# A change to a kernel

A Trainium2 kernel in raw Bass. Each change is traced through the code before it is run; then its result is given, and at the end why.

## The inputs

From the reference program:

~~~python
kernel_name = 'mk_perceiver_d4_seqx_r4_58e76d'
~~~

The reference program's inputs, by name, type and shape:

~~~text
x: float32 [8, 64, 256]
ctx_1024: float32 [8, 1601, 256]
mask_BxS2_bf1: bool [8, 1601]
mask_1x1xSxS2_fk1: float32 [1, 1, 64, 1601]
mask_BxSxS2_ff0: float32 [8, 64, 1601]
L0_xattn_ln_x_g: float32 [256]
L0_xattn_ln_x_b: float32 [256]
L0_xattn_ln_l_g: float32 [256]
L0_xattn_ln_l_b: float32 [256]
L0_xattn_qn_g: float32 [64]
L0_xattn_kn_g: float32 [64]
L0_xattn_Wq: float32 [256, 1024]
L0_xattn_Wkv: float32 [256, 2048]
L0_xattn_Wout: float32 [1024, 256]
L0_xattn_bout: float32 [256]
L0_attn_Wq: float32 [256, 256]
L0_attn_bq: float32 [256]
L0_attn_Wk: float32 [256, 256]
L0_attn_bk: float32 [256]
L0_attn_Wv: float32 [256, 256]
L0_attn_bv: float32 [256]
L0_attn_Wo: float32 [256, 256]
L0_attn_bo: float32 [256]
L0_ffn_Wr: float32 [256, 8]
L0_ffn_br: float32 [8]
L0_ffn_W1: float32 [8, 256, 256]
L0_ffn_b1: float32 [8, 256]
L0_ffn_W2: float32 [8, 256, 256]
L0_ffn_b2: float32 [8, 256]
L1_xattn_wq: float32 [256, 256]
L1_xattn_bq: float32 [256]
L1_xattn_wk: float32 [256, 256]
L1_xattn_bk: float32 [256]
L1_xattn_wv: float32 [256, 256]
L1_xattn_bv: float32 [256]
L1_xattn_wo: float32 [256, 256]
L1_xattn_bo: float32 [256]
L1_attn_ln_g: float32 [256]
L1_attn_ln_b: float32 [256]
L1_attn_f_in_w: float32 [1024, 256]
L1_attn_f_conv_w: float32 [512, 4]
L1_attn_f_conv_b: float32 [512]
L1_attn_f_xproj_w: float32 [96, 512]
L1_attn_f_dt_w: float32 [512, 64]
L1_attn_f_dt_b: float32 [512]
L1_attn_f_Alog: float32 [512, 16]
L1_attn_f_D: float32 [512]
L1_attn_f_out_w: float32 [256, 512]
L1_attn_b_in_w: float32 [1024, 256]
L1_attn_b_conv_w: float32 [512, 4]
L1_attn_b_conv_b: float32 [512]
L1_attn_b_xproj_w: float32 [96, 512]
L1_attn_b_dt_w: float32 [512, 64]
L1_attn_b_dt_b: float32 [512]
L1_attn_b_Alog: float32 [512, 16]
L1_attn_b_D: float32 [512]
L1_attn_b_out_w: float32 [256, 512]
L1_ffn_gate_w: float32 [8, 256]
L1_ffn_gate_b: float32 [8]
L1_ffn_w1: float32 [8, 256, 1024]
L1_ffn_b1: float32 [8, 1024]
L1_ffn_w3: float32 [8, 256, 1024]
L1_ffn_b3: float32 [8, 1024]
L1_ffn_w2: float32 [8, 512, 256]
L1_ffn_b2: float32 [8, 256]
L1_ffn_sw1: float32 [256, 1024]
L1_ffn_sb1: float32 [1024]
L1_ffn_sw3: float32 [256, 1024]
L1_ffn_sb3: float32 [1024]
L1_ffn_sw2: float32 [512, 256]
L1_ffn_sb2: float32 [256]
L2_xattn_Wq: float32 [256, 256]
L2_xattn_Wk: float32 [256, 256]
L2_xattn_Wv: float32 [256, 256]
L2_attn_in_proj_w: float32 [512, 256]
L2_attn_conv_w: float32 [256, 4]
L2_attn_conv_b: float32 [256]
L2_attn_x_proj_w: float32 [33, 256]
L2_attn_A_log: float32 [256, 16]
L2_attn_D_param: float32 [256]
L2_attn_out_proj_w: float32 [256, 256]
L2_ffn_Wr: float32 [256, 8]
L2_ffn_br: float32 [8]
L2_ffn_W1: float32 [8, 256, 1024]
L2_ffn_b1: float32 [8, 1024]
L2_ffn_W2: float32 [8, 1024, 256]
L2_ffn_b2: float32 [8, 256]
L3_xattn_Wq: float32 [256, 256]
L3_xattn_bq: float32 [256]
L3_xattn_Wk: float32 [256, 256]
L3_xattn_bk: float32 [256]
L3_xattn_Wv: float32 [256, 256]
L3_xattn_bv: float32 [256]
L3_xattn_Wp: float32 [256, 256]
L3_xattn_bp: float32 [256]
L3_attn_Wq: float32 [256, 256]
L3_attn_Wk: float32 [256, 64]
L3_attn_Wv: float32 [256, 64]
L3_attn_Wo: float32 [256, 256]
L3_ffn_W_qkv: float32 [256, 768]
L3_ffn_b_qkv: float32 [768]
L3_ffn_W_gate: float32 [256, 8]
L3_ffn_b_gate: float32 [8]
L3_ffn_W_experts: float32 [8, 256, 256]
L3_ffn_b_experts: float32 [8, 256]
~~~

## The kernel

This version passes the check below. Parts that the changes do not touch are left out, as marked.

~~~python
from contextlib import ExitStack, contextmanager
import numpy as np
import concourse.bass as bass
from concourse import mybir
P = 128
B, S, D = 8, 64, 256
N = B * S
NT = N // P
KT = D // P
CTX = 1601
CT = -(-CTX // P)
CLAST = CTX - (CT - 1) * P
# ... lines 13 to 33 left out
        self.eng, self.sem, self.n, self.i = eng, sem, 0, None
# ... lines 35 to 53 left out
def take_wait(L, n=0):
    L.nc.vector.memset(L.unused[:, n:n + 1], 0.0)
class Layer:
    def __init__(self, nc, ctx, aps):
        self.nc, self.aps = nc, aps
        def sb(name, shape, dt=F32):
            return ctx.enter_context(nc.sbuf_tensor(name, shape, dt))
        self.x = sb("x_tok", [P, NT, D])
        self.z = sb("z_tok", [P, NT, D])
        self.zT = sb("z_feat", [P, KT, N])
# ... lines 64 to 69 left out
        self.weights = [sb("weights_a", [P, WCOLS[0]]), sb("weights_b", [P, WCOLS[1]])]
# ... lines 71 to 77 left out
        def sem(n):
            return ctx.enter_context(nc.semaphore(n))
        self.routed_layers = 0
        self.ctx_ahead_loaded = sem("ctx_ahead_loaded")
# ... lines 82 to 87 stand in the diff
C_IDENT, C_FLIP, C_FOLD, C_HEADS, C_PAIR, C_HALF, C_CAUSAL, C_IOTA = 0, 128, 256, 320, 328, 360, 362, 426
C_NONHEAD, C_BLK64, C_BLK16 = 434, 434, 562
C_ALIBI = 690
C_PARITY = 690 + 16 * S
# ... lines 92 to 131 left out
def norm_vector(L, dve, chain, ln_stats_ready, rstd_ready, z_ready, z=None):
# ... lines 133 to 141 left out
    for h in range(2):
# ... lines 143 to 146 left out
        last.then_inc(z_ready, 1)
def norm_scalar(L, act, ln_stats_ready, rstd_ready, twice=False):
    nc = L.nc
    for h in range(2):
        rstd = L.rstd[:, 2 * h:2 * h + 2]
        act.wait_ge(ln_stats_ready, h + 1)
        nc.scalar.activation(rstd, L.mv[:, 2 * h:2 * h + 2, 1], ACT.Ln, scale=1.0 + EPS if twice else 1.0,
                             bias=L.eps[:, 1:2] if twice else L.eps[:, 0:1]).then_inc(rstd_ready, 1)
        act.wait_ge(rstd_ready, 2 * h + 1)
        nc.scalar.activation(rstd, rstd, ACT.Exp, scale=-0.5).then_inc(rstd_ready, 1)
def keep_busy(L, bank, n, cols=512):
    for _ in range(n):
        L.nc.tensor.matmul(bank[:, 0:cols], L.ident, L.const[:, 0:cols], start=True, stop=True)
def turn_tensor(L, pe, wide, zT_turned, z_ready, z=None):
    nc = L.nc
    z = z or L.z
    for h in range(2):
        pe.wait_ge(z_ready, h + 1)
        for k in range(KT):
            for t in (2 * h, 2 * h + 1):
                c = k * 2 * P + (t % 2) * P
                last = nc.tensor.transpose(wide[:, h, c:c + P], z[:, t, k * P:(k + 1) * P], L.ident)
        last.then_inc(zT_turned, 1)
def turned_half(wide, h):
    return wide[:, h, :].rearrange("p (k n) -> p k n", k=KT)
def self_attention(L, nc, name, w, off, scale, bias_cols, mask, turn_out, w_ready):
    with ExitStack() as ctx:
        def sb(n, shape, dt=F32):
            return ctx.enter_context(nc.sbuf_tensor(name + n, shape, dt))
        def sem(n):
            s = ctx.enter_context(nc.semaphore(name + n))
            sems.append(s)
            return s
        sems = []
        ps = ctx.enter_context(nc.psum_tensor(name + "banks", [P, 8, 512], F32))
        wq, wk, wv, wo = (w[:, o:o + KT * D].rearrange("p (k n) -> p k n", k=KT) for o in off)
        bq, bk, bv, bo = bias_cols or (None, None, None, None)
        qd = sb("q_of_head", [P, KT, B, 2, S])
        kT = sb("kT", [P, KT, N])
# ... lines 186 to 197 left out
        z_ready = sem("z_ready")
        hs_ready = sem("head_scale_ready")
        zT_turned = sem("zT_turned")
        zT_ready = sem("zT_ready")
# ... lines 202 to 226 left out
        with nc.Block() as block:
# ... lines 228 to 231 left out
            def _(dve):
# ... lines 233 to 241 left out
                dve.wait_ge(zT_turned, 2)
                nc.vector.tensor_copy(L.zT[:, :, N // 2:N], turned_half(ps, 1)).then_inc(zT_ready, 1)
# ... lines 244 to 258 left out
                else:
                    nc.vector.tensor_copy(kT[:, 1, :], ps[:, 7, :]).then_inc(qk_dve, 1)
# ... lines 261 to 310 left out
            def _(act):
                norm_scalar(L, act, ln_stats_ready, rstd_ready)
                act.wait_ge(zT_turned, 1)
                nc.scalar.activation(L.zT[:, :, 0:N // 2], turned_half(ps, 0), ACT.Copy).then_inc(zT_ready, 1)
# ... lines 315 to 327 left out
                if bk is not None:
                    nc.scalar.activation(kT[:, 0, :], ps[:, 5, :], ACT.Identity,
                                         bias=w[:, bk:bk + 1]).then_inc(qk_act, 1)
                else:
                    nc.scalar.activation(kT[:, 0, :], ps[:, 5, :], ACT.Copy).then_inc(qk_act, 1)
# ... lines 333 to 362 left out
            def _(pe):
# ... lines 364 to 367 left out
                pe.wait_ge(zT_ready, 2)
# ... lines 369 to 442 left out
def attention_and_experts(L, nc, w, w_ready, at):
    name, scale = "L3_ffn_", HD ** -0.5
    with ExitStack() as ctx:
        def sb(n, shape, dt=F32):
            return ctx.enter_context(nc.sbuf_tensor(name + n, shape, dt))
        def sem(n):
            s = ctx.enter_context(nc.semaphore(name + n))
            sems.append(s)
            return s
        sems = []
        ps = ctx.enter_context(nc.psum_tensor(name + "banks", [P, 8, 512], F32))
        wq, wk, wv = (w[:, at[n]:at[n] + KT * D].rearrange("p (k n) -> p k n", k=KT) for n in ("Wq", "Wk", "Wv"))
        wr = w[:, at["Wr"]:at["Wr"] + KT * E].rearrange("p (k n) -> p k n", k=KT)
        bq, bk, bv = (at[n] for n in ("bq", "bk", "bv"))
# ... lines 457 to 467 left out
        kT = sb("kT", [P, KT, N])
# ... lines 469 to 480 left out
        z_ready = sem("z_ready")
        hs_ready = sem("head_scale_ready")
        zT_turned = sem("zT_turned")
        zT_ready = sem("zT_ready")
# ... lines 485 to 522 left out
        with nc.Block() as block:
# ... lines 524 to 530 left out
            def _(dve):
# ... lines 532 to 539 left out
                dve.wait_ge(zT_turned, 2)
                nc.vector.tensor_copy(L.zT[:, :, N // 2:N], turned_half(ps, 1)).then_inc(zT_ready, 1)
# ... lines 542 to 553 left out
                nc.vector.tensor_scalar(kT[:, 1, :], ps[:, 7, :], w[:, bk + 1:bk + 2], None, ALU.add).then_inc(qk_dve, 1)
# ... lines 555 to 614 left out
            def _(act):
                norm_scalar(L, act, ln_stats_ready, rstd_ready)
                act.wait_ge(zT_turned, 1)
                nc.scalar.activation(L.zT[:, :, 0:N // 2], turned_half(ps, 0), ACT.Copy).then_inc(zT_ready, 1)
# ... lines 619 to 629 left out
                nc.scalar.activation(kT[:, 0, :], ps[:, 5, :], ACT.Identity, bias=w[:, bk:bk + 1]).then_inc(qk_act, 1)
# ... lines 631 to 674 left out
            def _(pe):
# ... lines 676 to 679 left out
                pe.wait_ge(zT_ready, 2)
# ... lines 681 to 697 left out
                def scores(half_n, k):
                    for t in (2 * half_n, 2 * half_n + 1):
                        for b in range(2):
                            tok = t * P + b * S
                            for j in range(4):
                                c = (t % 2) * 256 + (k * 2 + b) * S
                                last = nc.tensor.matmul(ps[:, j, c:c + S],
                                                        qd[32 * j:32 * j + 32, k, 2 * t + b, :, :].rearrange("p h s -> p (h s)"),
                                                        kT[32 * j:32 * j + 32, k, tok:tok + S], start=True, stop=True)
                    return last
                def expert(e):
# ... lines 709 to 711 left out
                    for t in range(NT):
                        for k in range(KT):
                            last = nc.tensor.matmul(y_view(e)[:, t, :], L.zT[:, k, t * P:(t + 1) * P],
# ... lines 715 to 781 left out
def load_l2_ahead(L, sp, part):
    if part < 2:
        sp.dma_start(L.ctx_ahead[part], L.aps["ctx_feat"][part].rearrange("(k p) n -> p k n", p=P)
                     ).then_inc(L.ctx_ahead_loaded, 16)
# ... lines 786 to 791 stand in the diff
CHUNKS = [(c, min(512, CTX - c)) for c in range(0, CTX, 512)]
def load_ctx_tok(sp, dst, src, sem):
    full = (CT - 1) * P
    sp.dma_start(dst[:, 0:CT - 1, :], src[0:full, :].rearrange("(t p) d -> p t d", p=P)).then_inc(sem, 16)
    sp.dma_start(dst[0:CLAST, CT - 1, :], src[full:CTX, :]).then_inc(sem, 16)
def tile_rows(t):
    return CLAST if t == CT - 1 else P
def l2_xattn(L, nc, w, w_ready, at):
    name = "L2_xattn_"
    PAIRS = B // 2
    RING = 4
    FEAT = 4
    HALVES = [(0, 7), (7, CT)]
    GROUPS = [(0, 4), (4, 4), (8, 4), (12, 1)]
    with ExitStack() as ctx:
        sems = []
        def sb(n, shape, dt=F32):
            return ctx.enter_context(nc.sbuf_tensor(name + n, shape, dt))
        def sem(n):
            s = ctx.enter_context(nc.semaphore(name + n))
            sems.append(s)
            return s
        ps = ctx.enter_context(nc.psum_tensor(name + "banks", [P, 8, 512], F32))
        wq, wk, wv = (w[:, at[n]:at[n] + KT * D].rearrange("p (k n) -> p k n", k=KT) for n in ("Wq", "Wk", "Wv"))
        qT = L.z[:, :, :].rearrange("p t d -> p (t d)").rearrange("p (k n) -> p k n", k=KT)
        oT = L.zT
        q2T = sb("q_by_Wk", [P, KT, N])
        cT = L.ctx_ahead + [sb("ctx_feat_%d" % n, [P, KT, CTX]) for n in range(2, FEAT)]
        ck = [sb("ctx_tok_%d" % n, [P, CT, D]) for n in range(RING)]
        mk = [L.mask_ahead, sb("mask_1", [P, CTX])]
        sc = sb("scores", [P, CTX])
        mx = sb("max", [P, len(CHUNKS)])
# ... lines 824 to 831 left out
        z_ready = sem("z_ready")
        zT_turned = sem("zT_turned")
        zT_ready = sem("zT_ready")
        q_projected = sem("q_projected")
# ... lines 836 to 838 left out
        mask_loaded = [sem("mask_loaded_%d" % n) for n in range(2)]
# ... lines 840 to 850 left out
        with nc.Block() as block:
            @block.sync
            def _(sp):
                def load_feat(b):
                    if b >= FEAT:
                        sp.wait_ge(scored, (b - FEAT) // 2 + 1)
                    sp.dma_start(cT[b % FEAT][:, :, :], L.aps["ctx_feat"][b].rearrange("(k p) n -> p k n", p=P)
                                 ).then_inc(cT_loaded[b % FEAT], 16)
                def load_tok(u):
                    for h, (a, c) in enumerate(HALVES):
                        for j in range(2):
# ... lines 862 to 864 left out
                            sp.dma_start(ck[b % RING][:, a:c, :], L.aps["ctx_tok_by_row"][b, :, a:c, :]
                                         ).then_inc(ck_loaded[b % RING][h], 16)
                def load_mask(u):
                    if u >= 2:
                        sp.wait_ge(s_taken, u - 1)
                    for j in range(2):
                        sp.dma_start(mk[u % 2][j * S:(j + 1) * S, :], L.aps["mask_BSS2"][2 * u + j]
                                     ).then_inc(mask_loaded[u % 2], 16)
# ... lines 873 to 880 left out
            def _(dve):
                chain = Chain(dve, dve_chain)
                norm_vector(L, dve, chain, ln_stats_ready, rstd_ready, z_ready)
                dve.wait_ge(zT_turned, 2)
                nc.vector.tensor_copy(L.zT[:, :, N // 2:N], turned_half(ps, 1)).then_inc(zT_ready, 1)
                def scores_taken(u):
                    if u == 0:
                        dve.wait_ge(L.ctx_ahead_loaded, 64)
                    else:
                        dve.wait_ge(mask_loaded[u % 2], 32 * ((u - 1) // 2) + 32)
# ... lines 891 to 921 left out
            def _(act):
                nc.scalar.preload_act_table_set("natural_log_exp_and_others")
                norm_scalar(L, act, ln_stats_ready, rstd_ready)
                act.wait_ge(zT_turned, 1)
                nc.scalar.activation(L.zT[:, :, 0:N // 2], turned_half(ps, 0), ACT.Copy).then_inc(zT_ready, 1)
                for m in range(KT):
                    act.wait_ge(q_projected, m + 1)
                    nc.scalar.activation(qT[:, m, :], ps[:, 2 + m, :], ACT.Copy).then_inc(q_ready, 1)
                for m in range(KT):
                    act.wait_ge(q_projected, KT + m + 1)
# ... lines 932 to 950 left out
            def _(pe):
# ... lines 952 to 955 left out
                pe.wait_ge(zT_ready, 2)
                for n, (wt, src, bank) in enumerate(((wq, L.zT, 2), (wk, qT, 0))):
                    pe.wait_ge(q_ready, 2 * n)
                    for m in range(KT):
# ... lines 960 to 962 left out
                        last.then_inc(q_projected, 1)
# ... lines 964 to 1034 left out
def l0_xattn(L, nc, w, w_ready, at):
    name = "L0_xattn_"
    INNER, DH = 1024, 64
# ... lines 1038 to 1056 left out
    with ExitStack() as ctx:
        sems = []
        def sb(n, shape, dt=F32):
            return ctx.enter_context(nc.sbuf_tensor(name + n, shape, dt))
        def sem(n):
            s = ctx.enter_context(nc.semaphore(name + n))
            sems.append(s)
            return s
        wide, bS, bO, bT = psum4(nc, ctx, name)
        wq, wk, wv = (w[:, at[n]:at[n] + KT * INNER].rearrange("p (k n) -> p k n", k=KT) for n in ("Wq", "Wk", "Wv"))
# ... lines 1067 to 1100 left out
        z_ready = sem("z_ready")
        zT_turned = sem("zT_turned")
        zT_ready = sem("zT_ready")
# ... lines 1104 to 1106 left out
        q_projected = sem("q_projected")
# ... lines 1108 to 1112 left out
        ctx_loaded = [sem("ctx_loaded_%d" % n) for n in range(2)]
        mask_loaded = sem("mask_loaded")
# ... lines 1115 to 1167 left out
        with nc.Block() as block:
            @block.sync
            def _(sp):
                near = (TILES - 1) * P
                def load_ctx(b):
# ... lines 1173 to 1178 left out
                    sp.dma_start(xn[b % 2][:, 0:TILES - 1, 0:D], far).then_inc(ctx_loaded[b % 2], 16)
                    sp.dma_start(xn[b % 2][0:NEAR, TILES - 1, 0:D], rows[near:CTX, :]).then_inc(ctx_loaded[b % 2], 16)
                def load_feat(b):
# ... lines 1182 to 1185 left out
                    sp.dma_start(xnT[b % 2][:, :, SCORES:CTX + 1], feat[:, :, FIRST:CTX]).then_inc(feat_loaded[b % 2], 16)
# ... lines 1187 to 1200 left out
                def load_mask(b):
                    if b >= 1:
                        sp.wait_ge(mask_ready, 2 * b)
                    for c, n in enumerate((FIRST, CTX - FIRST)):
                        row = L.aps["mask_BS2"][b:b + 1, c * FIRST:c * FIRST + n]
                        sp.dma_start(mrow8[c * S:(c + 1) * S, 0:n], row.broadcast_to([S, n])).then_inc(mask_loaded, 16)
# ... lines 1207 to 1244 left out
            def _(dve):
                chain = Chain(dve, dve_chain)
                def ctx_stats(b, tiles):
                    if tiles[0] == 0:
                        dve.wait_ge(ctx_loaded[b % 2], 32 * (b // 2) + 32)
# ... lines 1250 to 1281 left out
                dve.wait_ge(zT_turned, 2)
                for k in range(KT):
                    nc.vector.tensor_scalar(L.zT[:, k, N // 2:N], turned_half(wide, 1)[:, k, :],
                                            w[:, at["ln_l_gc"] + k:at["ln_l_gc"] + k + 1],
                                            w[:, at["ln_l_bc"] + k:at["ln_l_bc"] + k + 1], ALU.mult, ALU.add
                                            ).then_inc(zT_ready, 1)
# ... lines 1288 to 1443 left out
            def _(pool):
# ... lines 1445 to 1453 left out
                def mask_row(b):
                    if b:
                        pool.wait_ge(xn_ready, 3 * b + 3)
                    pool.wait_ge(mask_loaded, 32 * b + 32)
# ... lines 1458 to 1493 left out
            def _(act):
# ... lines 1495 to 1497 left out
                act.wait_ge(zT_turned, 1)
                for k in range(KT):
                    nc.scalar.activation(L.zT[:, k, 0:N // 2], turned_half(wide, 0)[:, k, :], ACT.Identity,
                                         scale=w[:, at["ln_l_gc"] + k:at["ln_l_gc"] + k + 1],
                                         bias=w[:, at["ln_l_bc"] + k:at["ln_l_bc"] + k + 1]).then_inc(zT_ready, 1)
# ... lines 1503 to 1514 left out
                def keys_turned(k, x):
# ... lines 1516 to 1518 left out
                    nc.scalar.activation(xnT[0][:, k, a:a + n * P], bT[:, 0, 0:n * P], ACT.Identity,
                                         scale=w[:, at["ln_x_gc"] + k:at["ln_x_gc"] + k + 1],
                                         bias=w[:, at["ln_x_bc"] + k:at["ln_x_bc"] + k + 1]).then_inc(xT_act, 1)
                for p in range(NQ):
                    act.wait_ge(q_projected, p + 1)
# ... lines 1524 to 1534 left out
                nc.scalar.activation(xnT[0][:, :, CTX + 1:KC], L.zT[:, :, 0:S - 1], ACT.Copy).then_inc(xT_act, 1)
# ... lines 1536 to 1606 left out
            def _(pe):
                pe.wait_ge(L.const_loaded, 16)
                turn_tensor(L, pe, wide, zT_turned, z_ready)
                pe.wait_ge(zT_ready, 4)
                pe.wait_ge(L.wq_loaded, 16)
                def project_q(p):
# ... lines 1613 to 1617 left out
                    last.then_inc(q_projected, 1)
# ... lines 1619 to 1734 left out
                def apply_v(s):
                    p = s % NQ
                    pe.wait_ge(ohT_ready, s + 1)
                    for k in range(KT):
                        for j in range(4):
                            c = 2 * p * DH + 32 * j
                            h = j // 2
                            last = nc.tensor.matmul(bO[32 * j:32 * (j + 1), 256:256 + S], wv[:, k, c:c + 32],
# ... lines 1743 to 1747 left out
                for s in range(STEPS + 2):
                    b, p = divmod(s, NQ)
# ... lines 1750 to 1786 left out
def l1_xattn(L, nc, w, w_ready, at):
    name = "L1_xattn_"
    QUADS = B * KT
    KU, VU = KT * len(CHUNKS), -(-CT // 2)
    UNITS = KU + VU
    SPARE_BANKS = (4, 6, 7)
    RING = 5
    TILE_ORDER = [CT - 1, *range(CT - 1)]
# ... lines 1795 to 1800 stand in the diff
            return ctx.enter_context(nc.sbuf_tensor(name + n, shape, dt))
        def sem(n):
            s = ctx.enter_context(nc.semaphore(name + n))
            sems.append(s)
            return s
# ... lines 1806 to 1812 stand in the diff
        qd = sb("q_of_head", [P, KT, B, 2, S])
        hs = sb("head_scale", [P, 2])
        hb = sb("head_bias", [P, KT, 2])
        sc = sb("scores", [P, 4, CTX])
        mx = sb("max", [P, 4, len(CHUNKS)])
# ... lines 1818 to 1830 left out
        z_ready = sem("z_ready")
        zT_turned = sem("zT_turned")
        zT_ready = sem("zT_ready")
        hs_ready = sem("head_scale_ready")
        q_projected = sem("q_projected")
        q_act = sem("q_act_ready")
        q_dve = sem("q_dve_ready")
        mask_loaded = sem("mask_loaded")
        ctx_loaded = [sem("ctx_loaded_%d" % n) for n in range(2)]
        unit_projected = sem("unit_projected")
        unit_ready = sem("unit_ready")
# ... lines 1842 to 1846 left out
        turned = sem("probs_turned")
        pT_ready = sem("probsT_ready")
        weighed = sem("weighed")
        att_ready = sem("att_ready")
# ... lines 1851 to 1856 stand in the diff
                return range(b * UNITS + KU, (b + 1) * UNITS)
            return range((b + 1) * UNITS, (b + 1) * UNITS + KU) if b + 1 < B else range(0)
        uses = [("unit", i) for i in range(KU)]
        for s in range(QUADS + 1):
            if s >= 1:
                uses += [("turn", CT * (s - 1) + n) for n in range(CT)]
            if s < QUADS:
                uses += [("unit", i) for i in units_of(s)]
        bank_of = {use: SPARE_BANKS[n % 3] for n, use in enumerate(uses)}
        bank_user_before = {use: uses[n - 3] for n, use in enumerate(uses) if n >= 3}
        def unit(i):
            b, u = divmod(i, UNITS)
            return b, u, bank_of["unit", i]
# ... lines 1870 to 1883 stand in the diff
                chain = Chain(dve, dve_chain)
                norm_vector(L, dve, chain, ln_stats_ready, rstd_ready, z_ready)
                dve.wait_ge(w_ready[0], w_ready[1])
                chain(nc.vector.tensor_scalar(hs[:, :], L.parity, HD ** -0.5, None, ALU.mult))
# ... lines 1888 to 1890 left out
                dve.wait_ge(zT_turned, 2)
                nc.vector.tensor_copy(L.zT[:, :, N // 2:N], turned_half(ps, 1)).then_inc(zT_ready, 1)
                dve.wait_ge(mask_loaded, 32)
                chain(nc.vector.tensor_scalar(mk[:, :], mk[:, :], -1e9, None, ALU.mult))
                dve.wait_ge(q_projected, 2)
# ... lines 1896 to 1898 left out
                def unit_taken(i):
                    b, u, bank = unit(i)
                    dve.wait_ge(unit_projected, i + 1)
                    if u < KU:
                        m, c = divmod(u, len(CHUNKS))
                        a, n = CHUNKS[c]
                        nc.vector.tensor_scalar(kT[:, m, a:a + n], ps[:, bank, 0:n], w[:, at["bk"] + m:at["bk"] + m + 1],
                                                None, ALU.add).then_inc(unit_ready, 1)
                    else:
                        v = u - KU
                        n = min(2, CT - 2 * v)
                        r = tile_rows(2 * v)
                        nc.vector.tensor_copy(V[0:r, 2 * v:2 * v + n, :],
                                              ps[0:r, bank, 0:n * D].rearrange("p (a n) -> p a n", n=D)).then_inc(unit_ready, 1)
                def scores_taken(s):
                    for i, c in enumerate(CHUNK_ORDER):
                        a, n = CHUNKS[c]
                        dve.wait_ge(scored, 4 * s + i + 1)
                        take_wait(L)
                        for j in range(4):
                            nc.vector.tensor_tensor_reduce(sc[:, j, a:a + n], ps[:, j, 0:n], mk[:, a:a + n], 1.0, -3.0e38,
# ... lines 1920 to 1930 left out
                def attended(s):
                    b, g = divmod(s, KT)
                    dve.wait_ge(weighed, CT * (s + 1))
                    chain(nc.vector.tensor_copy(rs_of[:, :], ps[:, 5, P:2 * P]))
                    chain(nc.vector.tensor_tensor(out[:, :, :].rearrange("p h s -> p (h s)"), ps[:, 5, 0:P], rs_of[:, :],
                                                  ALU.mult))
                    chain(nc.vector.tensor_scalar(even[:, :], out[:, 0, :], L.parity[:, 0:1],
                                                  w[:, at["bv"] + g:at["bv"] + g + 1], ALU.mult, ALU.add))
# ... lines 1939 to 1950 stand in the diff
                    if s >= 1:
                        attended(s - 1)
                    if s < QUADS:
                        units = units_of(s)
                        for n, i in enumerate(units):
                            unit_taken(i)
                            if n == 5:
                                inverse_sums(s)
                        if not units:
                            inverse_sums(s)
                for half in range(2):
                    dve.wait_ge(projected, half + 1)
                    nc.vector.tensor_tensor(L.x[:, 2 * half:2 * half + 2, :], L.x[:, 2 * half:2 * half + 2, :],
                                            ps[:, half, :].rearrange("p (b n) -> p b n", n=D), ALU.add)
            @block.scalar
# ... lines 1966 to 1978 stand in the diff
                        r = tile_rows(t)
                        act.wait_ge(turned, i + 1)
                        if i >= RING:
                            act.wait_ge(weighed, i - RING + 1)
                        nc.scalar.activation(pT[0:r, i % RING, :, :],
                                             ps[0:r, bank_of["turn", i], :].rearrange("p (a n) -> p a n", n=P), ACT.Copy).then_inc(pT_ready, 1)
                def exponentials(s):
# ... lines 1986 to 1988 left out
                    for j in range(4):
                        nc.scalar.activation(sc[:, j, :], sc[:, j, :], ACT.Exp, bias=nm[:, j:j + 1],
                                             accum_out=sm[:, j:j + 1]).then_inc(exp_ready, 1)
                for s in range(QUADS + 1):
                    if s >= 1:
                        weights_turned(s - 1)
                    if s < QUADS:
# ... lines 1996 to 2011 stand in the diff
                        if kind == "unit":
                            pe.wait_ge(unit_ready, i + 1)
                        else:
# ... lines 2015 to 2037 stand in the diff
                    if i == 0:
                        pe.wait_ge(unit_ready, b * UNITS + 4 * (g + 1))
                    pe.wait_ge(s_taken, 4 * (4 * s + i))
                    for j in range(4):
                        last = nc.tensor.matmul(ps[:, j, 0:n],
                                                qd[32 * j:32 * j + 32, g, b, :, :].rearrange("p h s -> p (h s)"),
                                                kT[32 * j:32 * j + 32, g, a:a + n], start=True, stop=True)
                    last.then_inc(scored, 1)
                def turn_weights(s, n):
# ... lines 2047 to 2052 left out
                    for j in range(4):
                        last = nc.tensor.transpose(ps[0:r, bank_of["turn", i], j * P:(j + 1) * P], sc[:, j, t * P:t * P + r], L.ident)
# ... lines 2055 to 2062 left out
                def weigh(s, n):
                    b, g = divmod(s, KT)
# ... lines 2065 to 2067 left out
                    if n == 0:
                        spread_inverse_sums(s)
                        pe.wait_ge(unit_ready, (b + 1) * UNITS)
                    pe.wait_ge(pT_ready, i + 1)
                    for j in range(4):
                        c = P * g + 32 * j
# ... lines 2074 to 2080 stand in the diff
                for s in range(QUADS + 1):
                    n = done = 0
                    for i, c in enumerate(CHUNK_ORDER):
                        while s >= 1 and n < TURNED_BEFORE[i]:
# ... lines 2085 to 2091 left out
                    if s < QUADS:
                        for i in units_of(s):
                            project_unit(i)
# ... lines 2095 to 2103 left out
def l3_xattn(L, nc, w, w_ready, at):
# ... lines 2105 to 2108 left out
    ALL = B * NG
    LAG = 3
    with ExitStack() as ctx:
        sems = []
        def sb(n, shape, dt=F32):
            return ctx.enter_context(nc.sbuf_tensor(name + n, shape, dt))
        def sem(n):
            s = ctx.enter_context(nc.semaphore(name + n))
            sems.append(s)
            return s
        ps = ctx.enter_context(nc.psum_tensor(name + "banks", [P, 8, 512], F32))
        wq, wk, wv, wp = (w[:, at[n]:at[n] + KT * D].rearrange("p (k n) -> p k n", k=KT)
                          for n in ("Wq", "Wk", "Wv", "Wp"))
        bq = w[:, at["bq"]:at["bq"] + D]
        bk = w[:, at["bk"]:at["bk"] + D]
        blk = L.const[:, C_BLK16:C_BLK16 + P]
        cT = sb("ctx_feat", [P, 2, KT, CTX])
# ... lines 2126 to 2141 left out
        z_ready = sem("z_ready")
        zT_turned = sem("zT_turned")
        zT_ready = sem("zT_ready")
        q_projected = sem("q_projected")
# ... lines 2146 to 2182 left out
        with nc.Block() as block:
# ... lines 2184 to 2199 left out
            def _(dve):
# ... lines 2201 to 2203 left out
                dve.wait_ge(zT_turned, 2)
                nc.vector.tensor_copy(L.zT[:, :, N // 2:N], turned_half(ps, 1)).then_inc(zT_ready, 1)
                dve.wait_ge(w_ready[0], w_ready[1])
                dve.wait_ge(q_projected, 1)
# ... lines 2208 to 2296 left out
            def _(act):
                nc.scalar.preload_act_table_set("natural_log_exp_and_others")
                norm_scalar(L, act, ln_stats_ready, rstd_ready)
                act.wait_ge(zT_turned, 1)
                nc.scalar.activation(L.zT[:, :, 0:N // 2], turned_half(ps, 0), ACT.Copy).then_inc(zT_ready, 1)
# ... lines 2302 to 2319 left out
            def _(pe):
# ... lines 2321 to 2324 left out
                pe.wait_ge(zT_ready, 2)
# ... lines 2326 to 2330 left out
                last.then_inc(q_projected, 1)
# ... lines 2332 to 2404 left out
                pe.wait_ge(oT_ready, B)
# ... lines 2406 to 2415 left out
def mamba(L, nc, name, w, at, w_ready, DI, R, b_row, turns, twice):
# ... lines 2417 to 2432 left out
    with ExitStack() as ctx:
        sems = []
        def sb(n, shape, dt=F32):
            return ctx.enter_context(nc.sbuf_tensor(name + n, shape, dt))
        def sem(n):
            s = ctx.enter_context(nc.semaphore(name + n))
            sems.append(s)
            return s
# ... lines 2441 to 2462 left out
        z_ready = sem("z_ready")
        first_rstd_ready = sem("first_rstd_ready")
        zT_turned = sem("zT_turned")
        zT_ready = sem("zT_ready")
# ... lines 2467 to 2500 left out
        with nc.Block() as block:
# ... lines 2502 to 2517 left out
            def _(dve):
# ... lines 2519 to 2521 left out
                for part in range(2):
                    dve.wait_ge(zT_turned, part + 1)
# ... lines 2524 to 2531 left out
                    last.then_inc(zT_ready, 1)
                if twice:
                    for k in range(KT):
                        g, b = at["ln_g"] + k, at["ln_b"] + k
                        turned = banks[:, 0:2, k * 2 * P:(k + 1) * 2 * P].rearrange("p h (b s) -> p h b s", s=S)
                        nc.vector.tensor_scalar(zT2[:, k, :].rearrange("p (h b s) -> p h b s", h=2, s=S),
                                                turned[:, :, :, ::-1],
                                                w[:, g:g + 1], w[:, b:b + 1], ALU.mult, ALU.add
                                                ).then_inc(zT_ready, 1)
# ... lines 2541 to 2619 left out
            def _(act):
# ... lines 2621 to 2632 left out
                for d, pre in enumerate(turns):
# ... lines 2634 to 2648 left out
                    for q in range(PC):
# ... lines 2650 to 2657 left out
                        nc.scalar.activation(part, part, ACT.Ln, bias=1.0).then_inc(dt_logs_ready, 1)
# ... lines 2659 to 2714 left out
            def _(pe):
# ... lines 2716 to 2767 left out
                pe.wait_ge(zT_ready, KT)
                for m in range(MT):
                    project(0, m, 0)
                if ND > 1:
                    pe.wait_ge(zT_ready, 2 * KT)
# ... lines 2773 to 2863 left out
    ps = logit_ps.rearrange("p (t e) -> p t e", e=E)
# ... lines 2865 to 2881 left out
        last = nc.vector.max(mx8[:, t, :], sel[:, t, :])
    chain(last)
    for t in range(NT):
        last = nc.vector.max_index(ix8[:, t, :], mx8[:, t, :], sel[:, t, :])
# ... lines 2886 to 2900 left out
def route_vector(L, nc, dve, chain, T, logit_ps, counts_ps, w, at, kind, sems):
# ... lines 2902 to 2904 left out
    ps = logit_ps.rearrange("p (t e) -> p t e", e=E)
    iota = L.const[:, C_IOTA:C_IOTA + E].unsqueeze(1).broadcast_to([P, NT, E])
    if "br" in at:
        bias = w[:, at["br"]:at["br"] + E]
# ... lines 2909 to 2923 left out
        last = nc.vector.max(mx8[:, t, :], sel[:, t, :])
    chain(last)
    for t in range(NT):
        last = nc.vector.max_index(ix8[:, t, :], mx8[:, t, :], sel[:, t, :])
# ... lines 2928 to 2930 left out
        last = nc.vector.tensor_tensor(choice[:, c, :, :], iota, b8(ixf[:, :, c]), ALU.is_equal)
# ... lines 2932 to 2954 left out
        last = nc.vector.tensor_tensor(gates[:, c, :, :], choice[:, c, :, :], base[:, :, :], ALU.mult)
# ... lines 2956 to 2964 left out
        last = nc.vector.tensor_tensor(gates[:, c, :, :], choice[:, c, :, :], comb[:, :, :], ALU.mult)
    chain(last)
    chain(nc.vector.tensor_reduce(pos_f[:, :, :], gates[:, :, :, :], AX.X, ALU.add))
def routed_experts(L, nc, name, w, at, w_ready, kind, src, F, swiglu, shared):
# ... lines 2969 to 2972 left out
    use, L.routed_layers = L.routed_layers, L.routed_layers + 1
    with ExitStack() as ctx:
        sems = []
        def sb(n, shape, dt=F32):
            return ctx.enter_context(nc.sbuf_tensor(name + n, shape, dt))
        def sem(n):
            s = ctx.enter_context(nc.semaphore(name + n))
            sems.append(s)
            return s
        ps = ctx.enter_context(nc.psum_tensor(name + "banks", [P, 8, 512], F32))
# ... lines 2983 to 3015 left out
        z_ready = sem("z_ready")
        zT_turned = sem("zT_turned")
        zT_ready = sem("zT_ready")
# ... lines 3019 to 3072 left out
        with nc.Block() as block:
# ... lines 3074 to 3112 left out
            def _(pool):
                pool.wait_ge(slots_filled, 16)
                pool.wait_ge(pos_ready, 1)
                pool.wait_ge(z_ready, 2)
# ... lines 3117 to 3131 left out
            def _(dve):
# ... lines 3133 to 3135 left out
                dve.wait_ge(zT_turned, 2)
                nc.vector.tensor_copy(L.zT[:, :, N // 2:N], turned_half(ps, 1)).then_inc(zT_ready, 1)
# ... lines 3138 to 3161 left out
                def features(j):
                    dve.wait_ge(x_turned, j + 1)
                    if j >= 2:
                        dve.wait_ge(projected, G * (j - 1))
                    nc.vector.tensor_copy(xT[:, j % 2, :, :], xps).then_inc(xT_ready, 1)
# ... lines 3167 to 3205 left out
            def _(act):
                norm_scalar(L, act, ln_stats_ready, rstd_ready)
                act.wait_ge(zT_turned, 1)
                nc.scalar.activation(L.zT[:, :, 0:N // 2], turned_half(ps, 0), ACT.Copy).then_inc(zT_ready, 1)
# ... lines 3210 to 3215 left out
                def shared_part():
                    act.wait_ge(shared_loaded, 32)
                    for m in range(MF):
                        for n in range(2):
# ... lines 3220 to 3224 left out
                            nc.scalar.activation(linS[:, pair % 2, :], S_PAIRS[pair % 3][0], ACT.Identity,
                                                 bias=wb[:, 2, c:c + 1]).then_inc(s_lin_ready, 1)
# ... lines 3227 to 3236 left out
                def swiglu_part(j, g):
# ... lines 3238 to 3241 left out
                    for c in range(4):
                        b = b1 + bias_of(g, c)
                        nc.scalar.activation(lin[:, n % 2, c, :], a_bank(j, g)[:, c, :], ACT.Identity,
                                             bias=wb[:, j % 3, b:b + 1]).then_inc(lin_ready, 1)
# ... lines 3246 to 3248 left out
                def relu_part(j, g):
# ... lines 3250 to 3252 left out
                    for c in range(4):
                        b = b1 + bias_of(g, c)
                        last = nc.scalar.activation(hT[:, j % 2, 4 * g + c, :], a_bank(j, g)[:, c, :], ACT.Relu,
                                                    bias=wb[:, j % 3, b:b + 1])
# ... lines 3257 to 3271 left out
            def _(pe):
# ... lines 3273 to 3275 left out
                pe.wait_ge(zT_ready, 2)
# ... lines 3277 to 3376 left out
                if not shared:
                    keep_busy(L, ps[:, 3, :], 10)
# ... lines 3379 to 3390 left out
def slot_experts(L, nc, name, w, at, w_ready, src):
# ... lines 3392 to 3395 left out
    with ExitStack() as ctx:
        sems = []
        def sb(n, shape, dt=F32):
            return ctx.enter_context(nc.sbuf_tensor(name + n, shape, dt))
        def sem(n):
            s = ctx.enter_context(nc.semaphore(name + n))
            sems.append(s)
            return s
        ps = ctx.enter_context(nc.psum_tensor(name + "banks", [P, 8, 512], F32))
# ... lines 3405 to 3418 left out
        z_ready = sem("z_ready")
        zT_turned = sem("zT_turned")
        zT_ready = sem("zT_ready")
# ... lines 3422 to 3453 left out
        with nc.Block() as block:
            @block.sync
            def _(sp):
                L.load_next_weights(sp)
# ... lines 3458 to 3463 stand in the diff
                norm_vector(L, dve, chain, ln_stats_ready, rstd_ready, z_ready)
                dve.wait_ge(zT_turned, 2)
                nc.vector.tensor_copy(L.zT[:, :, N // 2:N], turned_half(ps, 1)).then_inc(zT_ready, 1)
                dve.wait_ge(w_ready[0], w_ready[1])
                dve.wait_ge(logits_ready, 1)
                b8 = lambda a: a.unsqueeze(2).broadcast_to([P, NT, E])
                over_t = lambda c: w[:, c:c + E].unsqueeze(1).broadcast_to([P, NT, E])
                iota = L.const[:, C_IOTA:C_IOTA + E].unsqueeze(1).broadcast_to([P, NT, E])
# ... lines 3472 to 3525 left out
            def _(act):
                norm_scalar(L, act, ln_stats_ready, rstd_ready)
                act.wait_ge(zT_turned, 1)
                nc.scalar.activation(L.zT[:, :, 0:N // 2], turned_half(ps, 0), ACT.Copy).then_inc(zT_ready, 1)
# ... lines 3530 to 3536 left out
                for h in range(2):
                    act.wait_ge(projected, 2 * h + 1)
                    for e in range(h * HE, (h + 1) * HE):
                        c = (e - h * HE) * C
                        last = nc.scalar.activation(hT[:, 0, e * C:(e + 1) * C], hidden_bank(h, 0)[:, c:c + C], ACT.Relu,
                                                    bias=we[:, e, ob:ob + 1])
                    last.then_inc(hidden_act, 1)
            @block.tensor
            def _(pe):
# ... lines 3546 to 3548 left out
                pe.wait_ge(zT_ready, 2)
# ... lines 3550 to 3612 left out
        self.at, self.n, self.parts = {}, 0, []
    def add(self, name, cols, make):
        self.at[name] = self.n
# ... lines 3616 to 3629 left out
        k.add(n, KT, lambda i, n=n: _col(i["L0_attn_" + n]))
# ... lines 3631 to 3691 left out
        k.add(name, KT, lambda i, n=n: _col(i["L3_ffn_b_qkv"][n * D:(n + 1) * D]))
# ... lines 3693 to 3704 left out
        add = lambda n: np.concatenate([i["L1_ffn_" + n], i["L1_ffn_s" + n][None]], axis=0)
# ... lines 3706 to 3722 left out
        k.add(n, D, lambda i, n=n: _bc(i["L3_xattn_" + n]))
# ... lines 3724 to 3729 left out
        k.add(n, KT, lambda i, n=n: _col(i["L1_xattn_" + n]))
# ... lines 3731 to 3739 left out
        k.add(n, KT, lambda i, n=n: _col(i["L1_attn_" + n]))
# ... lines 3741 to 3777 left out
        k.add(n, 1, lambda i, n=n: np.concatenate([g(i, n), g(i, n)]).reshape(P, 1))
# ... lines 3779 to 3783 left out
        k.add(n, D, lambda i, n=n: _bc(g(i, n)))
# ... lines 3785 to 3791 left out
def program(nc, aps, out, layers):
    with ExitStack() as ctx:
        L = Layer(nc, ctx, aps)
        L.x_loaded, L.small_loaded, L.const_loaded, L.wq_loaded, L.rest_loaded = (
            ctx.enter_context(nc.semaphore(n)) for n in ("x_loaded", "small_loaded", "const_loaded", "wq_loaded", "rest_loaded"))
# ... lines 3797 to 3799 left out
        def load_weights(eng, n):
            cols = packs[n][1].n
            eng.dma_start(L.weights[n % 2][:, 0:cols], aps["w_" + packs[n][0]]).then_inc(weights_loaded[n % 2], 16)
        def load_first(sp, part):
            at, cols = packs[0][1].at, packs[0][1].n
            source = aps["w_" + packs[0][0]]
            def columns(a, c, sem):
                sp.dma_start(L.weights[0][:, a:c], source[:, a:c]).then_inc(sem, 16)
            if part == "x":
                sp.dma_start(L.x[:, :, :], aps["x"].rearrange("(t p) d -> p t d", p=P)).then_inc(L.x_loaded, 16)
                columns(0, at["Wq"], L.small_loaded)
                sp.dma_start(L.const[:, 0:C_ALIBI], aps["const"][:, 0:C_ALIBI]).then_inc(L.const_loaded, 16)
                columns(at["Wq"], at["Wk"], L.wq_loaded)
            if part == "rest":
                sp.dma_start(L.const[:, C_ALIBI:], aps["const"][:, C_ALIBI:]).then_inc(L.rest_loaded, 16)
                columns(at["Wk"], at["Wv"], L.rest_loaded)
                columns(at["Wv"], cols, weights_loaded[0])
        L.load_first = load_first
# ... lines 3818 to 3828 left out
def kernel(_layers=None, **inputs):
# ... lines 3830 to 3840 left out
    aps = {n: nc.dram_tensor("in_" + n, a.shape, mybir.dt.from_np(a.dtype), kind="ExternalInput").ap()
# ... lines 3842 to 3855 left out
~~~

## The check

Each version is built for the chip and then run in the instruction-level simulator with its race detector on. The run must end, and the outputs must be finite and agree with the reference within bounds. A version can fail by a data race, a semaphore race, a deadlock, NaN or inf, wrong values, a read of memory that it has not written, or a refusal by the build. The simulator fills memory that was never written with NaN and refuses most reads of bytes that still belong to an earlier tile. The race detector takes semaphore waits and drains, with what follows from them, as order. Queue order serves between TensorE's matmuls and transposes, except in the row-tile case below; on another engine it does not order a compute instruction's write after an earlier compute instruction's read, whatever the distance. It also counts as data races, when nothing orders them, two engines on one PSUM bank and 32-partition quadrant, reads included; two matmuls from different row tiles of one tiling mode into one bank and quadrant; and two Pool instructions in which different Q7 cores both read or both write the same 16 partitions, the cores being counted from each operand's start partition. A wait on an engine's compute instruction covers its earlier compute instructions. Most reads of SBUF or PSUM bytes last written under another tensor's name are refused, padding included.

## Change 1, to the kernel above

~~~diff
--- before.py
+++ after.py
@@ -82,6 +82,8 @@
         c = L2_WEIGHT_COLS + KT * CTX * np.arange(3)
         self.ctx_ahead = [self.weights[0][:, c[n]:c[n + 1]].rearrange("p (k n) -> p k n", k=KT) for n in range(2)]
         self.mask_ahead = self.weights[0][:, c[2]:c[2] + CTX]
+        self.l1_ctx_ahead_loaded = sem("l1_ctx_ahead_loaded")
+        self.l1_ctx_ahead = self.weights[0][:, c[1]:c[2]].rearrange("p (k n) -> p k n", k=KT)
         self.scattered = sem("slots_scattered")
         self.y_stored = [sem("slots_stored_%d" % s) for s in range(3)]
         self.y_gathered = [sem("slots_gathered_%d" % t) for t in range(NT)]
@@ -786,6 +788,8 @@
     else:
         for j in range(2):
             sp.dma_start(L.mask_ahead[j * S:(j + 1) * S, :], L.aps["mask_BSS2"][j]).then_inc(L.ctx_ahead_loaded, 16)
+def load_l1_ahead(L, sp):
+    sp.dma_start(L.l1_ctx_ahead, L.aps["ctx_feat"][0].rearrange("(k p) n -> p k n", p=P)).then_inc(L.l1_ctx_ahead_loaded, 16)
 def end_layer(nc, sems):
     nums = sorted(s.num if hasattr(s, "num") else s for s in sems)
     nc.all_engine_barrier(sems_to_clear=range(nums[0], nums[-1] + 1))
@@ -1795,6 +1799,7 @@
     CHUNK_ORDER = (3, 0, 1, 2)
     TURNED_BEFORE = (1, 5, 9, 13)
     WEIGHED_AFTER = (0, 5, 9, 13)
+    HEAD_UNITS = (2, 3)
     with ExitStack() as ctx:
         sems = []
         def sb(n, shape, dt=F32):
@@ -1806,7 +1811,7 @@
         ps = ctx.enter_context(nc.psum_tensor(name + "banks", [P, 8, 512], F32))
         wq, wk, wv, wo = (w[:, at[n]:at[n] + KT * D].rearrange("p (k n) -> p k n", k=KT)
                           for n in ("wq", "wk", "wv", "wo"))
-        cT = [sb("ctx_feat_%d" % n, [P, KT, CTX]) for n in range(2)]
+        cT = [L.l1_ctx_ahead] + [sb("ctx_feat_%d" % n, [P, KT, CTX]) for n in range(2)]
         kT = sb("kT", [P, KT, CTX])
         V = sb("V", [P, CT, D])
         mk = sb("mask", [P, CTX])
@@ -1851,6 +1856,8 @@
         projected = sem("projected")
         def by_batch(a):
             return a.rearrange("p (b s) -> p b s", s=S)
+        def features(b):
+            return cT[0 if b == 0 else 1 + (b - 1) % 2]
         def units_of(s):
             b, g = divmod(s, KT)
             if g == 0:
@@ -1870,14 +1877,15 @@
         with nc.Block() as block:
             @block.sync
             def _(sp):
-                for b in range(B):
-                    if b >= 2:
+                for h in range(2):
+                    sp.dma_start(mk[h * S:(h + 1) * S, :], L.aps["mask_SS2"]).then_inc(mask_loaded, 16)
+                for b in range(1, B):
+                    if b >= 3:
                         sp.wait_ge(unit_projected, (b - 1) * UNITS)
-                    sp.dma_start(cT[b % 2][:, :, :], L.aps["ctx_feat"][b].rearrange("(k p) n -> p k n", p=P)
-                                 ).then_inc(ctx_loaded[b % 2], 16)
-                    if b == 0:
-                        for h in range(2):
-                            sp.dma_start(mk[h * S:(h + 1) * S, :], L.aps["mask_SS2"]).then_inc(mask_loaded, 16)
+                    sp.dma_start(features(b)[:, :, :], L.aps["ctx_feat"][b].rearrange("(k p) n -> p k n", p=P)
+                                 ).then_inc(ctx_loaded[(b - 1) % 2], 16)
+                    if b == 2:
+                        sp.wait_ge(unit_projected, UNITS)
                         L.load_next_weights(sp)
             @block.vector
             def _(dve):
@@ -1939,12 +1947,9 @@
                     nc.vector.scalar_tensor_tensor(aT[:, g, b * S:(b + 1) * S], out[:, 1, :], L.parity[:, 1:2], even[:, :],
                                                    ALU.mult, ALU.add).then_inc(att_ready, 1)
                 nc.vector.memset(ones[:, :], 1.0)
-                for i in range(KU):
-                    unit_taken(i)
-                    if i == 3:
-                        chain(nc.vector.tensor_tensor(L.x[:, :, :], L.x[:, :, :],
-                                                      w[:, at["bo"]:at["bo"] + D].unsqueeze(1).broadcast_to([P, NT, D]),
-                                                      ALU.add))
+                chain(nc.vector.tensor_tensor(L.x[:, :, :], L.x[:, :, :],
+                                              w[:, at["bo"]:at["bo"] + D].unsqueeze(1).broadcast_to([P, NT, D]),
+                                              ALU.add))
                 for s in range(QUADS + 1):
                     if s < QUADS:
                         scores_taken(s)
@@ -1966,13 +1971,26 @@
             def _(act):
                 nc.scalar.preload_act_table_set("natural_log_exp_and_others")
                 norm_scalar(L, act, ln_stats_ready, rstd_ready)
+                act.wait_ge(w_ready[0], w_ready[1])
+                def first_keys(i):
+                    m, c = divmod(i, len(CHUNKS))
+                    a, n = CHUNKS[c]
+                    act.wait_ge(unit_projected, i + 1)
+                    nc.scalar.activation(kT[:, m, a:a + n], ps[:, bank_of["unit", i], 0:n], ACT.Identity,
+                                         bias=w[:, at["bk"] + m:at["bk"] + m + 1]).then_inc(unit_ready, 1)
+                for i in range(HEAD_UNITS[0]):
+                    first_keys(i)
                 act.wait_ge(zT_turned, 1)
                 nc.scalar.activation(L.zT[:, :, 0:N // 2], turned_half(ps, 0), ACT.Copy).then_inc(zT_ready, 1)
+                for i in range(*HEAD_UNITS):
+                    first_keys(i)
                 act.wait_ge(hs_ready, 1)
                 act.wait_ge(q_projected, 1)
                 for h in range(2):
                     nc.scalar.activation(qd[:, 0, :, h, :], by_batch(ps[:, 2, :]), ACT.Identity, bias=hb[:, 0, h:h + 1],
                                          scale=hs[:, h:h + 1]).then_inc(q_act, 1)
+                for i in range(HEAD_UNITS[1], KU):
+                    first_keys(i)
                 def weights_turned(s):
                     for n, t in enumerate(TILE_ORDER):
                         i = CT * s + n
@@ -1996,16 +2014,6 @@
                         exponentials(s)
             @block.tensor
             def _(pe):
-                keep_busy(L, ps[:, 7, :], 1)
-                keep_busy(L, ps[:, 7, :], 1, 128)
-                turn_tensor(L, pe, ps, zT_turned, z_ready)
-                pe.wait_ge(w_ready[0], w_ready[1])
-                pe.wait_ge(zT_ready, 2)
-                for m in range(KT):
-                    for k in range(KT):
-                        last = nc.tensor.matmul(ps[:, 2 + m, :], wq[:, k, m * P:(m + 1) * P],
-                                                L.zT[:, k, :], start=(k == 0), stop=(k == KT - 1))
-                    last.then_inc(q_projected, 1)
                 def wait_for_bank(use):
                     if use in bank_user_before:
                         kind, i = bank_user_before[use]
@@ -2015,23 +2023,37 @@
                             pe.wait_ge(pT_ready, i + 1)
                 def project_unit(i):
                     b, u, bank = unit(i)
-                    if u == 0:
-                        pe.wait_ge(ctx_loaded[b % 2], 16 * (b // 2) + 16)
+                    if i == 0:
+                        pe.wait_ge(w_ready[0], w_ready[1])
+                        pe.wait_ge(L.l1_ctx_ahead_loaded, 16)
+                    elif u == 0:
+                        pe.wait_ge(ctx_loaded[(b - 1) % 2], 16 * ((b - 1) // 2) + 16)
                     wait_for_bank(("unit", i))
                     if u < KU:
                         m, c = divmod(u, len(CHUNKS))
                         a, n = CHUNKS[c]
                         for k in range(KT):
                             last = nc.tensor.matmul(ps[:, bank, 0:n], wk[:, k, m * P:(m + 1) * P],
-                                                    cT[b % 2][:, k, a:a + n], start=(k == 0), stop=(k == KT - 1))
+                                                    features(b)[:, k, a:a + n], start=(k == 0), stop=(k == KT - 1))
                     else:
                         for t in range(2 * (u - KU), min(2 * (u - KU) + 2, CT)):
                             r = tile_rows(t)
                             for k in range(KT):
                                 last = nc.tensor.matmul(ps[0:r, bank, (t % 2) * D:(t % 2 + 1) * D],
-                                                        cT[b % 2][:, k, t * P:t * P + r], wv[:, k, :],
+                                                        features(b)[:, k, t * P:t * P + r], wv[:, k, :],
                                                         start=(k == 0), stop=(k == KT - 1))
                     last.then_inc(unit_projected, 1)
+                for i in range(HEAD_UNITS[0]):
+                    project_unit(i)
+                turn_tensor(L, pe, ps, zT_turned, z_ready)
+                for i in range(*HEAD_UNITS):
+                    project_unit(i)
+                pe.wait_ge(zT_ready, 2)
+                for m in range(KT):
+                    for k in range(KT):
+                        last = nc.tensor.matmul(ps[:, 2 + m, :], wq[:, k, m * P:(m + 1) * P],
+                                                L.zT[:, k, :], start=(k == 0), stop=(k == KT - 1))
+                    last.then_inc(q_projected, 1)
                 def scores(s, i, c):
                     b, g = divmod(s, KT)
                     a, n = CHUNKS[c]
@@ -2074,7 +2096,7 @@
                         last = nc.tensor.matmul(ps[32 * j:32 * j + 32, 5, 0:P], V[0:r, t, c:c + 32], pT[0:r, i % RING, j, :],
                                                 start=(n == 0), stop=(n == CT - 1), tile_position=(0, 32 * j))
                     last.then_inc(weighed, 1)
-                for i in range(KU):
+                for i in range(HEAD_UNITS[1], KU):
                     project_unit(i)
                 pe.wait_ge(q_act, 2)
                 pe.wait_ge(q_dve, 2)
@@ -3458,6 +3480,7 @@
                 for h in range(2):
                     sp.dma_start(we[:, h * HE:(h + 1) * HE, :], src[h * HE:(h + 1) * HE].rearrange("e p c -> p e c")
                                  ).then_inc(expert_loaded[h], 16)
+                load_l1_ahead(L, sp)
             @block.vector
             def _(dve):
                 chain = Chain(dve, dve_chain)
~~~

### Trace

1. Hunks in order.
 - Layer: adds semaphore `l1_ctx_ahead_loaded` and view `l1_ctx_ahead` on `weights[0]` columns c[1]:c[2].
 - `load_l1_ahead`: one DMA of ctx_feat[0], +16.
 - l1: `HEAD_UNITS = (2, 3)`; `cT` becomes the ahead view plus two sb buffers; `features(b)` is added.
 - sync: mask first, batches 1..7, a new wait before `load_next_weights`.
 - vector: the loop `unit_taken(i)` over KU goes and the bo add stays.
 - scalar: `first_keys` for units 0..7, incrementing `unit_ready`.
 - tensor: `keep_busy` goes, units 0,1 come before the turn, unit 2 after it, then q, then 3..7.
 - slot_experts: calls `load_l1_ahead`.

2. Ahead buffer. `ctx_ahead[1]` has the same columns and the same tensor name, so no foreign-name read arises. The view is [P, KT, CTX], matching the DMA source. L2 uses `weights[0]`, since `L2_WEIGHT_COLS` lie in front of c[0]. By layer parity slot_experts (two xattn steps before L2's parity partner) fits `weights[0]` and l1_xattn `weights[1]`; the `packs` list is left out. slot_experts needs only the columns of its own pack, well below c[1] (at least 3202 columns in). Readers of the earlier, wide L0 pack are behind `end_layer` barriers. The semaphore belongs to the Layer and is allocated before any layer's own range, so `end_layer` should not clear it.

3. Does the next weight load overwrite the view too soon? At b == 2 sp executes `sp.wait_ge(unit_projected, UNITS)`, with UNITS = 8 + 7 = 15. All of batch 0's readers of `cT[0]` are units 0..14, so the wait covers them. Batch 1's DMA was issued before it, so nothing is starved.

4. Ring of two. b=1 goes to cT[1], ctx_loaded[0]=16; b=2 to cT[2], ctx_loaded[1]=16; b=3 waits for 2*15=30 and reuses cT[1] after batch 1, raising ctx_loaded[0] to 32; b=7 waits for 90 and reuses cT[1] after b=5. PE waits 16*((b-1)//2)+16: b=1 gives 16, b=3 gives 32, b=7 gives 64. Each b=3-style load follows PE's wait for the earlier count, so two loads never share a count. SBUF in the layer does not grow: still two sb feature buffers.

5. Banks. Uses 0..7 map to 4,6,7,4,6,7,4,6. The turn writes banks 0 and 1, q writes 2 and 3, weigh writes 5. These are disjoint. The removed `keep_busy` wrote bank 7 and carried no wait. `w_ready` is now waited on in `project_unit(0)`, before wq and wk are read.

6. Head progress. PE: units 0,1 need only weights and the ahead load. ACT: after `norm_scalar`, w_ready, keys 0 and 1, then `zT_turned` 1. PE turns after z_ready, which DVE gives with ACT's rstd; `norm_scalar` stands before `first_keys`, so no cycle. PE's unit 2 uses bank 7 unblocked. q waits for zT_ready 2, from ACT and DVE. Unit 3 waits for `unit_ready` 1, unit 4 for 2, ... unit 7 for 5; ACT gives these after `q_act`. No deadlock is visible.

7. Operands. ACT reads PSUM F32 and writes SBUF F32 with a [P,1] bias: legal. `w` columns bk are read after ACT's own w_ready wait. The bo add on DVE follows DVE's w_ready wait and is chained.

8. Who increments `unit_ready` now? ACT for units 0..7, and DVE from unit 8 on, through `unit_taken`. Formerly DVE alone gave every one, so the count named the unit. Is DVE's increment for unit 8 ordered after ACT's for 6 and 7?
 - PE after the head: `q_act` 2 and `q_dve` 2. ACT's q_act increments precede keys 3..7, so they say nothing of 6 and 7.
 - PE scores(0): `unit_ready` >= 0*15 + 4*1 = 4.
 - PE project_unit(8): n = 8, the user before is n = 5, unit 5: `unit_ready` >= 6. Only ACT can have incremented so far, so keys 0..5 are finished, no more.
 - DVE: scores_taken(0) waits on `scored` 1..4, given by PE. Then unit_taken(8) waits for `unit_projected` 9 and increments `unit_ready`.
 - PE project_unit(9): n = 9, user before is unit 6 in bank 4: `unit_ready` >= 7.
 The seventh increment can be ACT's for unit 6 or DVE's for unit 8. Either meets the wait.

9. Could another line order them? `inverse_sums(0)` presumably waits for ACT's exponentials, which follow all first keys, but it runs at n == 5, after DVE has taken units 8..13. `unit_taken` prints only the `unit_projected` wait. Lines 1920 to 1930, the tail of scores_taken among them, are left out; for s = 0 no ACT exponential has been made for it to wait on, and ACT's exponentials themselves need the maxima. PE's `s_taken` waits are met by DVE. Nothing printed joins ACT's units 6,7 to DVE's unit 8.

10. Consequence. If DVE's increment meets the wait for 7, PE writes bank 4 for unit 9 while ACT may still read unit 6 there, and likewise unit 10 waits for 8 over bank 6 and unit 7. In ordinary timing ACT has about two short activations left while PE computes sixteen score matmuls and DVE four chunks, so values should be right. The order is nevertheless only one of timing. The mixed `zT_ready` differs: its wait needs every increment.

11. Remaining places. scores(1) waits for 8, with the same mixed count. From batch 1 on DVE alone increments, and by then exp_ready-type waits have ordered ACT's head. kT bytes written by ACT are read by PE in scores(0) after count 4, which only ACT can supply if PE has not yet projected unit 8; that one holds.

12. Weighing. Ahead load, ring, banks and deadlock hold. The fault is the shared `unit_ready`: PE's wait for 7 before unit 9 can be met by ACT's unit 6 or DVE's unit 8, unordered. The detector works on order rather than timing, so a semaphore race is the expected first report; the bank 4 data race behind it ranks second.

Verdict before the run: it fails with a semaphore race (chance of passing: 14 in 100).

### Result

The version failed with a semaphore race.

~~~text
SemaphoreRace: DVE (I-10711) increments semaphore 243:L1_xattn_unit_ready from 8 to 9 and is not ordered after PE (I-12400)'s wait for it >= 7, which can be met by Activation (I-11614) (incremented it to 7) and also by this update: on hardware the wait may pass after either.
~~~

## Trying a fix

Step 8 found this: DVE I-10711, raising `L1_xattn_unit_ready` from 8 to 9, is `unit_taken(8)`; PE I-12400's wait for 7 precedes unit 9; Activation I-11614 is unit 6's key. DVE's first increment must follow all eight of ACT's, so `unit_taken` is the place.

~~~diff
--- before.py
+++ after.py
@@ -1908,4 +1908,6 @@
                     b, u, bank = unit(i)
                     dve.wait_ge(unit_projected, i + 1)
+                    if i == KU:
+                        dve.wait_ge(unit_ready, KU)
                     if u < KU:
                         m, c = divmod(u, len(CHUNKS))
~~~

DVE's first increment now follows ACT's eight, so it is ordered after every increment that PE's waits for 7 and 8 count; later counts name units again. ACT's last keys need only `unit_projected` 8, which PE gives before `scores`, so no cycle arises. The count 8 exceeds nothing ACT supplies. What remains is a fault the first message hid, perhaps around the ahead buffer or left-out lines; that seems the smaller risk. Chance of passing: 87 in 100.

The patched version passed the check.

The run confirms the added order; the patched version was not run on a chip. The patch cures the fault: PE's waits for 7 and 8 now count ACT's keys alone, and its later waits can no longer pass with one of those keys missing. It gives up the overlap of DVE's unit 8 with ACT's last keys. "need only `unit_projected` 8" is too narrow: in ACT's code those keys also follow waits for `hs_ready` and `q_projected`, met before `scores`.

## Why change 1 failed

The message applies a rule: an increment must not be able to meet a wait in place of one that the wait means to count, unless it is ordered after the wait or after those counted. Before the change DVE alone incremented, so the count named the unit. A chip could be harmed (not run): the Trainium skill's PSUM page says that an overlap of two engines in one bank and quadrant raises `PSUM_COLLISION` and that colliding reads return wrong data.

The trace in hindsight. Step 8 decided it: it named the wait and both increments that can meet it. Its numbers recount correctly: bank 4 for units 6 and 9, and waits of 4, 6 and 7.

Step 6 is wrong where it says that ACT gives the counts 1 to 5 "after `q_act`". Keys 0, 1 and 2 stand before the `q_act` activations in ACT's code, so only counts 4 and 5 come after them. Its finding of no deadlock is not affected.

Step 2's weight parity rested on the left-out `packs` list, and step 11's "exp_ready-type waits" on left-out lines. Step 9 could not see the tail of `scores_taken`; the result settles that nothing there orders the pair. The bank 4 data race that step 10 described and step 12 ranked second is closed in the patched version by the same wait.

To carry over. When a change splits a counting semaphore's increments between two engines, check for each wait that every increment of either engine which the wait does not mean to count comes after the wait, or after the increments that it does count. A wait for the hand-over count before the first increment of the engine that takes over is one way to supply that order.
